# A change to a kernel

A Trainium2 kernel in raw Bass. Each change is traced through the code before it is run; then its result is given, and at the end why.

## The inputs

The reference program's inputs, by name, type and shape:

~~~text
x: float32 [100000, 128]
src: int32 [25000]
dst: int32 [25000]
edge_attr_50: float32 [25000, 50]
edge_weight: float32 [25000]
L0_gnn_W_n2m: float32 [128, 64]
L0_gnn_W_edge: float32 [50, 64]
L0_gnn_W_q: float32 [64, 64]
L0_gnn_b_q: float32 [64]
L0_gnn_W_k: float32 [64, 64]
L0_gnn_b_k: float32 [64]
L0_gnn_W_v: float32 [64, 64]
L0_gnn_b_v: float32 [64]
L0_gnn_W_e: float32 [64, 64]
L0_gnn_W_skip: float32 [64, 64]
L0_gnn_b_skip: float32 [64]
L0_gnn_W_beta: float32 [192, 1]
L0_gnn_W_m2n: float32 [64, 128]
L1_gnn_w1: float32 [128, 128]
L1_gnn_w2: float32 [128, 128]
L1_gnn_b: float32 [128]
~~~

## The kernel

This version passes the check below. Parts that the changes do not touch are left out, as marked.

~~~python
from contextlib import ExitStack
import concourse.bass as bass
from concourse import mybir
F32 = mybir.dt.float32
BF16 = mybir.dt.bfloat16
I32 = mybir.dt.int32
ALU = mybir.AluOpType
ACT = mybir.ActivationFunctionType
AX_X = mybir.AxisListType.X
P = 128
D = 128
DM = 64
R = 50
# ... lines 14 to 17 left out
U = 4
# ... lines 19 to 24 left out
def wait(eng, sem, value):
    if not (isinstance(value, int) and value <= 0):
        eng.wait_ge(sem, value)
def live(k, lag, n):
    return not isinstance(k, int) or 0 <= k - lag < n
def back(k, u, it, lag):
    return k - lag, (u - lag) % U, it + (u - lag) // U
def uses(n, slot):
    return -(-(n - slot) // U)
def run_steps(eng, n, lag, step):
    first, whole = max(1, -(-lag // U)), (n - 1) // U
    for k in range(first * U):
        step(k, k % U, k // U)
    with eng.Fori(first, whole) as it:
        for u in range(U):
# ... lines 40 to 46 stand in the diff
    T = -(-E // (P * U)) * U
    EP = P * T
    G = -(-N // (GN * U)) * U
    assert G == T and G * GN - N < GN and EP - E < T
    VLAST = T - (EP - E)
    T2 = T // 2
    T4 = T // NJ
    G1 = T2 // 2
    GC = G1 + 8
    UV = 12
    h_tab = nc.dram_tensor("h_tab", (N, D), F32, kind="Internal").ap()
    h_two = nc.dram_tensor("h_two", (GC * GN, D), F32, kind="Internal").ap()
    hd_scr = nc.dram_tensor("hd_scr", (T2, P, 2 * D), F32, kind="Internal").ap()
# ... lines 60 to 65 stand in the diff
    with ExitStack() as ctx:
        def sb(name, shape, dt=F32):
            return ctx.enter_context(nc.sbuf_tensor(name, shape, dt))
        def sem(name):
            return ctx.enter_context(nc.semaphore(name))
        pt = ctx.enter_context(nc.psum_tensor("pt", [P, 2, 512], F32))
# ... lines 72 to 79 stand in the diff
        scan_buf = sb("scan_buf", [P, H * (4 * T + 1)])
        def scan_part(first, n):
            return scan_buf[:, H * first:H * (first + n)].rearrange("p (h t) -> p h t", h=H)
        rmax = scan_part(0, T + 1)
# ... lines 84 to 90 left out
        ones_t = sb("ones_t", [P, T])
        ew_t = sb("ew_t", [P, T])
        gidx = sb("gidx", [P, T, 2], I32)
        sidx = sb("sidx", [P, T], I32)
# ... lines 95 to 105 stand in the diff
        xg = sb("xg", [P, U, GN])
        alpha_row = alpha[:, :, :].rearrange("p h t -> p (h t)")
        hd2 = [alpha_row[:, 2 * D * i:2 * D * (i + 1)] for i in range(3)]             + [ring_b[:, 2:4, :].rearrange("p a f -> p (a f)")]
        stats_b = sb("stats_b", [P, U, 2, 3])
# ... lines 110 to 132 left out
        ident = sb("ident", [P, P])
        a_kv = sb("a_kv", [P, 2 * DM])
        a_q = sb("a_q", [P, DM])
        b_kvq = sb("b_kvq", [P, 3 * DM])
# ... lines 137 to 141 left out
        w1_sb = sb("w1_sb", [P, D])
        w2_sb = sb("w2_sb", [P, D])
        bias_x2 = bias3[:, 0:D + 1].rearrange("p (a n) -> p a n", a=1).to_broadcast([P, 2, D + 1])
        bias_z4 = bias3[:, 2 * D + 1:3 * D + 1].rearrange("p (a n) -> p a n", a=1).to_broadcast([P, NJ, D])
        n2mT = hpre[0:DM, 0, 0:D]
        kvq_w = hpre[0:DM, 0, D:D + 3 * DM]
        e_w = hpre[0:DM, 0, 320:384]
        skip_w = hpre[0:DM, 0, 384:448]
        edgeT = hpre[0:DM, 0, 448:448 + R]
        m2n_w = hpre[0:DM, 1, 0:D]
        beta_w = hpre[0:DM, 1, 128:131]
        bskip = hpre[0:DM, 1, 132:133]
        wnsT = hpre[0:DM, 1, 136:264]
        brow = hout_own[0:1, 0, 0:3 * D + 1]
# ... lines 156 to 158 left out
        d_int = [val[:, 1, c, :].bitcast(I32) for c in range(3)]
        s_int = val[:, 1, 3, :].bitcast(I32)
# ... lines 161 to 163 left out
        pad_i = val[0:1, 1, 9, 0:P].bitcast(I32)
        zrows = big[0:EP - E, 0:R]
        dst_all = big[:, 0:EP]
        CH = EP // 8
# ... lines 168 to 172 left out
        drop = val[:, 1, 10, :]
        drop_p = val[:, 1, 11, 0:1]
        drop_row = val[0:1, 1, 12, 0:P]
        drop_i = val[0:1, 1, 13, 0:1].bitcast(I32)
        one_dst, one_src, one_ew = (q_sb[:, 0, i:i + 1] for i in range(3))
        sum_a = hpre[:, 0, 0:D]
        sum_b = hpre[:, 0, D:2 * D]
        keepT = hpre[:, 0, 2 * D:3 * D]
        cumT = hpre[:, 1, 0:P + 1]
# ... lines 182 to 191 stand in the diff
            "lv_b1", "rs_b1", "h_b1", "na_b1",
            "h_cp", "agg_b2", "run_b2", "t_d2", "hT_d2", "mm_d2", "u_d2", "bn_d2", "lv_d2", "rs_d2", "out_d2", "na_d2",
            "ag_c", "t_c", "tc_c", "mm_c", "u_c", "bn_c", "lv_c", "rs_c", "z_c")}
        ring = {n: [sem(f"{n}{u}") for u in range(U)] for n in (
            "xs_in", "xd_in", "ea_in", "xg_in", "xgT_in", "h_st",
            "hd_st", "h_sc", "hs_in", "hg_in", "z_st", "hd_in", "z_sc")}
        last = T // U * 16
        n0 = N - GN
        def node0(g):
            return n0 if isinstance(g, int) and g == G - 1 else g * GN
        def rows_of(tab, g):
            b = node0(g)
            if isinstance(b, int):
                return tab[b:b + GN, :].rearrange("(p j) f -> p (j f)", j=NJ)
            return tab[bass.ds(b, GN), :].rearrange("(p j) f -> p (j f)", j=NJ)
        def store_group(eng, tab, st, j, ju):
            if isinstance(j, int) and j == G - 1:
                for q in range(U):
                    eng.wait_ge(ring[st][q], last - (16 if q == ju else 0))
            eng.dma_start(rows_of(tab, j), hout[ju]).then_inc(ring[st][ju], 16)
# ... lines 212 to 220 left out
        def h_uses(g):
            return 16 * (g // U + 1) if g < G1 else 16 * ((g - G1) // UV + 1)
        def bank_of(g):
            return (g - G1 + 1) % 2 if g >= G1 else 0
# ... lines 225 to 256 stand in the diff
            for i in range(3):
# ... lines 258 to 281 stand in the diff
                if U <= g < G1:
                    sp.wait_ge(S["u_d2"], g - U + 1)
                elif g >= G1 + UV:
                    sp.wait_ge(S["u_d2"], g - UV + 1)
                if g == G1:
                    sp.wait_ge(S["os_b1"], T2)
                if g == GC:
                    for q in range(U):
                        sp.wait_ge(ring["h_sc"][q], 32 * uses(T2, q))
                sp.dma_start(h_rows(g), rows_of(h_two if g < GC else h_tab, g)).then_inc(h_sem(g), 16)
            for g in range(GC):
                sp.dma_start(rows_of(h_two, g), rows_of(h_tab, g)).then_inc(S["h_cp"], 16)
            sp.wait_ge(S["h_cp"], 16 * GC)
            sp.wait_ge(S["mm_d1"], G)
            sp.wait_ge(S["pre_d1"], G)
# ... lines 297 to 308 left out
            for q in range(U):
                sp.wait_ge(ring["hd_st"][q], 16 * uses(T2, q))
# ... lines 311 to 321 left out
        def _(gp):
            gp.memset(ident[:, :], 0.0).then_inc(S["id0"], 1)
            gp.wait_ge(S["id0"], 1)
            gp.affine_select(out=ident[:, :], in_=ident[:, :], compare_op=ALU.not_equal, fill=1.0, base=0,
                             pattern=[[-1, P]], channel_multiplier=1).then_inc(S["id1"], 1)
# ... lines 327 to 332 stand in the diff
                gp.memset(ea_in[:, 0, :], 0.0).then_inc(S["g_one"], 1)
                gp.wait_ge(S["g_one"], 1)
                gp.wait_ge(S["ranked"], 1)
                top_edge, top_place = gp.to_reg(E - 1), gp.to_reg(E)
                def send(t, last_row, seen):
                    col = lambda a: a[:, bass.ds(t, 1)]
                    gp.dma_start(ea_in[0:P - 1, 0, :], ea[0:(P - 1) * T, :].rearrange("(p t) r -> p t r", t=T)
                                 [:, bass.ds(t, 1), :].rearrange("p a r -> p (a r)")).then_inc(S["g_ea"], 16)
                    if last_row:
                        gp.dma_start(ea_in[P - 1:P, 0, :], ea[bass.ds(t + (P - 1) * T, 1), :]).then_inc(S["g_ea"], 16)
                    gp.tensor_copy(idx2[:, 0, 0:1], col(rank_i)).then_inc(S["g_one"], 1)
                    gp.tensor_copy(idx2[:, 0, 1:2], col(rank1_i)).then_inc(S["g_one"], 1)
                    gp.tensor_copy(one_dst.bitcast(I32), col(d_int[0])).then_inc(S["g_one"], 1)
                    gp.tensor_copy(one_src.bitcast(I32), col(s_int)).then_inc(S["g_one"], 1)
                    gp.tensor_copy(one_ew, col(ew_t)).then_inc(S["g_one"], 1)
                    gp.wait_ge(S["g_one"], 1 + 5 * (t + 1))
                    gp.wait_ge(S["g_ea"], seen + (32 if last_row else 16))
                    gp.sem_inc(S["issued"], 1)
                    for tab, one, i, top in ((src_tab[:, :], one_src.bitcast(I32), 0, top_edge),
                                             (ew_tab[:, :], one_ew, 0, top_edge),
                                             (ea_s[:, :], ea_in[:, 0, :], 0, top_edge),
                                             (dst_tab[:, :], one_dst.bitcast(I32), 1, top_place)):
                        gp.indirect_dma_start(out=tab, in_=one, in_offset=None, bounds_check=top, oob_is_err=False,
                                              out_offset=bass.IndirectOffsetOnAxis(ap=idx2[:, 0, i:i + 1], axis=0))\
                            .then_inc(S["g_out"], 16)
                    gp.wait_ge(S["g_out"], 64 * (t + 1))
                with gp.Fori(0, VLAST) as t:
                    send(t, True, 32 * t)
                with gp.Fori(VLAST, T) as t:
                    send(t, False, 16 * t + 16 * VLAST)
                gp.dma_start(s_int[0:P - 1, :], src_s[0:1, 0:(P - 1) * T].rearrange("a (p t) -> (a p) t", t=T))\
                    .then_inc(S["g_back"], 16)
                gp.dma_start(s_int[P - 1:P, 0:VLAST], src_s[0:1, (P - 1) * T:E]).then_inc(S["g_back"], 16)
                gp.dma_start(ew_t[0:P - 1, :], ew_s[0:1, 0:(P - 1) * T].rearrange("a (p t) -> (a p) t", t=T))\
                    .then_inc(S["g_back"], 16)
                gp.dma_start(ew_t[P - 1:P, 0:VLAST], ew_s[0:1, (P - 1) * T:E]).then_inc(S["g_back"], 16)
# ... lines 369 to 393 stand in the diff
                             ALU.mult).then_inc(S["sc_pool"], 1)
            for q in range(U):
                gp.wait_ge(ring["h_st"][q], last)
            gp.wait_ge(S["h_cp"], 16 * GC)
            for k in range(T2):
# ... lines 399 to 401 left out
                for i in range(2):
                    gp.indirect_dma_start(out=h_tab[:, :],
                                          out_offset=bass.IndirectOffsetOnAxis(ap=sidx[:, 2 * k + i:2 * k + i + 1], axis=0),
                                          in_=hd2[u][:, i * D:(i + 1) * D], in_offset=None, bounds_check=top_row,
                                          oob_is_err=False).then_inc(ring["h_sc"][u], 16)
            for q in range(U):
                gp.wait_ge(ring["h_sc"][q], 32 * uses(T2, q))
            gp.wait_ge(S["t_a"], T)
            gp.wait_ge(S["mm_b1"], T2)
            for k in range(T + 3):
                if k < T:
# ... lines 413 to 415 left out
                    gp.indirect_dma_start(out=ring_a[:, u, :], out_offset=None, in_=h_tab[:, :],
                                          in_offset=bass.IndirectOffsetOnAxis(ap=gidx[:, k, 0:1], axis=0))\
# ... lines 418 to 426 left out
            for k in range(T):
# ... lines 428 to 430 left out
                gp.indirect_dma_start(out=out[:, :],
                                      out_offset=bass.IndirectOffsetOnAxis(ap=sidx[:, k:k + 1], axis=0),
                                      in_=hout[q % U][:, i * D:(i + 1) * D], in_offset=None, bounds_check=top_row,
                                      oob_is_err=False).then_inc(ring["z_sc"][q % U], 16)
        @block.tensor
        def _(pe):
            pe.wait_ge(S["w_in"], 16 * 16)
            pe.matmul(pk[:, 0, 0:3 * DM], n2mT, kvq_w, start=True, stop=True).then_inc(S["wprod"], 1)
            pe.matmul(pk[0:R, 1, 0:DM], edgeT, e_w, start=True, stop=True).then_inc(S["wprod"], 1)
            pe.matmul(pt[0:DM, 0, 0:P], skip_w, n2mT, start=True, stop=True).then_inc(S["wprod"], 1)
            pe.wait_ge(S["wcopy"], 2)
            pe.matmul(pt[:, 1, 0:D + 1], wnsT, r_c[:, :], start=True, stop=True).then_inc(S["wprod"], 1)
            pe.matmul(pd[0:1, 0, 0, 0:D + 1], bskip, r_c[:, :], start=True, stop=True).then_inc(S["wprod"], 1)
# ... lines 444 to 469 stand in the diff
                        for j in (2 * b, 2 * b + 1):
# ... lines 471 to 477 stand in the diff
            pe.wait_ge(S["sc"], 2)
            pe.transpose(pt[:, 1, 0:H], cumT[0:H, 0:P], ident[0:H, 0:H]).then_inc(S["sc_pe"], 1)
            pe.wait_ge(S["sc"], 4)
            pe.transpose(pt[0:DM + H, 0, 0:P], sum_a[:, 0:DM + H], ident[:, :])
            pe.transpose(pt[0:DM + H, 0, P:2 * P], sum_b[:, 0:DM + H], ident[:, :]).then_inc(S["sc_pe"], 1)
            pe.wait_ge(S["sc"], 5)
            pe.transpose(pt[:, 1, 0:DM + H], cumT[0:DM + H, 0:P], ident[0:DM + H, 0:DM + H]).then_inc(S["sc_pe"], 1)
            pe.wait_ge(S["sc"], 6)
            def b1_turn(k):
# ... lines 487 to 489 left out
                pe.transpose(pt[:, 1, 0:P], o3[:, k % 2, :], ident[:, :]).then_inc(S["t_b1"], 1)
# ... lines 491 to 500 left out
            def d2_turn(g):
                pe.wait_ge(h_sem(g), h_uses(g))
                if g == G1:
                    pe.wait_ge(S["oT_b1"], T2)
# ... lines 505 to 537 left out
            pe.transpose(pt[:, 0, P:2 * P], sum_b, ident[:, :]).then_inc(S["sc_pe"], 1)
            pe.wait_ge(S["sc"], 8)
            pe.transpose(pt[:, 1, 0:D], cumT[:, 0:P], ident[:, :]).then_inc(S["sc_pe"], 1)
            for k in range(T4 + 1):
# ... lines 542 to 552 left out
                if k > 0:
# ... lines 554 to 559 left out
                    for i in range(NJ):
                        o = pk[:, j % 2, i * D:(i + 1) * D]
                        pe.matmul(o, xgT[:, j % 2, i * P:(i + 1) * P], w1_sb[:, :], start=False, stop=False)
                        mm = pe.matmul(o, xgT[:, 2 + j % 2, i * P:(i + 1) * P], w2_sb[:, :], start=False,
                                       stop=i == NJ - 1)
                    mm.then_inc(S["mm_c"], 1)
        def inv_std(act, spread, per, log_v, r, mv_sem, lv_sem, rs_sem, j):
            wait(act, mv_sem, j + 1)
            act.activation(log_v, spread, ACT.Ln, bias=eps_c[:, 0:1], scale=per).then_inc(lv_sem, 1)
            wait(act, lv_sem, j + 1)
            act.activation(r, log_v, ACT.Exp, scale=-0.5).then_inc(rs_sem, 1)
        def exp_minus(act, e, logit, cl_sem, em_sem, j):
            act.activation(e, logit, ACT.Relu, bias=top_c[:, 0:1]).then_inc(cl_sem, 1)
            wait(act, cl_sem, j + 1)
            act.activation(e, e, ACT.Exp, bias=top_c[:, 0:1], scale=-1.0).then_inc(em_sem, 1)
        eps_c = sb("eps_c", [P, 1])
# ... lines 576 to 581 stand in the diff
            act.activation(a_q[:, :], pk[:, 0, 2 * DM:3 * DM], ACT.Copy)
            act.wait_ge(S["wprod"], 2)
            act.activation(b_kvq[0:R, 0:DM], pk[0:R, 1, 0:DM], ACT.Copy)
            act.activation(b_kvq[0:R, DM:2 * DM], pk[0:R, 1, 0:DM], ACT.Copy)
            act.wait_ge(S["wprod"], 3)
            act.activation(wnsT, pt[0:DM, 0, 0:P], ACT.Copy).then_inc(S["wcopy"], 1)
            act.wait_ge(S["wprod"], 4)
            act.activation(w_sx[:, 0:D + 1], pt[:, 1, 0:D + 1], ACT.Copy).then_inc(S["wcopy"], 1)
            act.wait_ge(S["id1"], 1)
            act.activation(w_sx[:, D + 1:2 * D + 1], ident[:, :], ACT.Copy).then_inc(S["wcopy"], 1)
            def scale_rows(ju, n, first=0):
                for i in range(first, n):
                    ins = act.activation(hout[ju][:, i * D:(i + 1) * D], hpre[:, ju, i * D:(i + 1) * D],
                                         ACT.Identity, bias=nb_of(ju, i), scale=rs_of(ju, i))
                return ins
            def step_a(k, u, it):
                if live(k, 1, T):
                    j, ju, _ = back(k, u, it, 1)
                    wait(act, S["kv_a"], j + 1)
                    wait(act, S["pr_a"], j - 1)
                    kv = pk[:, ju % 2, DM:2 * DM].rearrange("p (h c) -> p h c", h=H)
                    vo = val[:, :, :, j] if isinstance(j, int) else \
                        val[:, :, :, bass.ds(j, 1)].rearrange("p h c a -> p h (c a)")
                    act.activation(vo, kv, ACT.Copy).then_inc(S["v_a"], 1)
# ... lines 606 to 615 stand in the diff
                    exp_minus(act, em[:, u % 2, :], pd[:, u % 2, :, D], S["cl_d1"], S["em_d1"], k)
                if live(k, 3, T):
                    g, gu, itg = back(k, u, it, 3)
                    wait(act, S["nb_d1"], g + 1)
                    wait(act, ring["h_st"][gu], 16 * itg)
                    scale_rows(gu, NJ - 1)
                if live(k, 1, T):
                    wait(act, S["bn_d1"], j + 1)
                    act.activation(lv[:, ju, :, :], stats[:, ju, :, :, 2], ACT.Ln, bias=eps_c[:, 0:1], scale=1.0 / D)\
                        .then_inc(S["lv_d1"], 1)
                if live(k, 3, T):
                    scale_rows(gu, NJ, NJ - 1).then_inc(S["na_d1"], 1)
# ... lines 628 to 634 stand in the diff
            def b1_evict(k):
                act.wait_ge(S["t_b1"], k + 1)
                if k > 1:
                    act.wait_ge(S["mm_b1"], k - 1)
                act.activation(ring_b[:, k % 2, :], pt[:, 1, 0:P], ACT.Copy).then_inc(S["oT_b1"], 1)
            def b1_gate(j):
# ... lines 641 to 644 left out
                act.activation(pair[:, j % 2, :].rearrange("p (i f) -> p i f", i=2),
                               pd_bank[:, j % 2, :, D + 1:2 * D + 1], ACT.Copy).then_inc(S["xb_b1"], 1)
# ... lines 647 to 656 left out
            def d2_evict(g):
# ... lines 658 to 660 left out
                act.activation(xgT[:, g % 2, :], pt[:, bank_of(g), :], ACT.Copy).then_inc(S["hT_d2"], 1)
# ... lines 662 to 701 left out
            for k in range(T4 + 3):
                if k < T4:
# ... lines 704 to 707 left out
                    act.activation(xgT[:, u, :], pd_bank[:, u, 0, :], ACT.Copy)
                    act.activation(xgT[:, 2 + u, :], pd_bank[:, u, 1, :], ACT.Copy).then_inc(S["tc_c"], 1)
# ... lines 710 to 714 left out
        def _(dve):
            chain = [0]
            s_ch = sem("chain")
            def link(ins):
# ... lines 719 to 744 stand in the diff
            link(dve.tensor_tensor(brow_r, brow, brow_b[0:1, 0, :], ALU.subtract))
# ... lines 746 to 757 stand in the diff
                dve.wait_ge(S["g_iota"], 2)
                dve.tensor_copy(dst_all, dst_all.bitcast(I32)).then_inc(S["g_rank"], 1)
                dve.tensor_copy(jrow, jrow.bitcast(I32)).then_inc(S["g_rank"], 1)
                dve.tensor_copy(eidx, eidx.bitcast(I32)).then_inc(S["g_rank"], 1)
                dve.tensor_copy(d_f[0], d_int[0]).then_inc(S["g_rank"], 1)
                dve.memset(rank, 0.0).then_inc(S["g_rank"], 1)
                done = 5
                dve.wait_ge(S["g_rank"], done)
                for c in range(EP // CH):
                    some = dst_all[:, c * CH:(c + 1) * CH]
                    with dve.Fori(0, T) as t:
                        own, me = d_f[0][:, bass.ds(t, 1)], eidx[:, bass.ds(t, 1)]
                        dve.tensor_scalar(hits, jrow, me, None, ALU.is_lt).then_inc(S["g_rank"], 1)
                        dve.wait_ge(S["g_rank"], t * 4 + (done + 1))
                        dve.scalar_tensor_tensor(out=hits, in0=some, scalar=own, in1=hits, op0=ALU.is_equal,
                                                 op1=ALU.mult).then_inc(S["g_rank"], 1)
                        dve.wait_ge(S["g_rank"], t * 4 + (done + 2))
                        dve.scalar_tensor_tensor(out=hits, in0=some, scalar=own, in1=hits, op0=ALU.is_lt,
                                                 op1=ALU.add).then_inc(S["g_rank"], 1)
                        dve.wait_ge(S["g_rank"], t * 4 + (done + 3))
                        dve.reduce_sum(part[:, bass.ds(t, 1)], hits, AX_X).then_inc(S["g_rank"], 1)
                        dve.wait_ge(S["g_rank"], t * 4 + (done + 4))
                    done += 4 * T
                    dve.tensor_tensor(rank, rank, part, ALU.add).then_inc(S["g_rank"], 1)
                    dve.tensor_scalar(eidx, eidx, -float(CH), None, ALU.add).then_inc(S["g_rank"], 1)
                    done += 2
                    dve.wait_ge(S["g_rank"], done)
                dve.tensor_copy(rank_i, rank).then_inc(S["g_rank"], 1)
                dve.wait_ge(S["g_rank"], done + 1)
                dve.tensor_scalar(rank1_i, rank, 1.0, None, ALU.add).then_inc(S["ranked"], 1)
# ... lines 788 to 801 left out
            dve.tensor_copy(em[:, 0, 0:1], ones_t[:, 0:1]).then_inc(S["wcopy"], 1)
# ... lines 803 to 815 left out
            def step_a(k, u, it):
                if live(k, 1, T):
                    j, ju, _ = back(k, u, it, 1)
                    wait(dve, S["q_a"], j + 1)
                    dve.scalar_tensor_tensor(out=prod[:, ju % 2, :], in0=pk[:, ju % 2, 0:DM], scalar=QSCALE,
                                             in1=q_sb[:, ju % 2, :], op0=ALU.mult, op1=ALU.mult).then_inc(S["pr_a"], 1)
                if live(k, 0, T):
                    wait(dve, S["em_d1"], k + 1)
                    dve.tensor_scalar(ep[:, u % 2, :], em[:, u % 2, :], 1.0, None, ALU.add).then_inc(S["ep_d1"], 1)
                if live(k, 1, T):
                    wait(dve, S["pr_a"], j + 1)
                    ao = alpha[:, :, j:j + 1] if isinstance(j, int) else alpha[:, :, bass.ds(j, 1)]
                    dve.reduce_sum(ao, prod[:, ju % 2, :].rearrange("p (h c) -> p h c", h=H), AX_X)\
                        .then_inc(S["al_a"], 1)
                if live(k, 0, T):
                    wait(dve, S["ep_d1"], k + 1)
                    dve.reciprocal(beta[:, u % 2, :], ep[:, u % 2, :]).then_inc(S["be_d1"], 1)
                if live(k, 0, T):
                    wait(dve, ring["xg_in"][u], 16 * (it + 1))
                    wait(dve, S["na_d1"], k - U + 1)
                    wait(dve, S["be_d1"], k + 1)
                    for i in range(NJ):
                        ins = dve.scalar_tensor_tensor(
                            out=hpre[:, u, i * D:(i + 1) * D], in0=pd[:, u % 2, i, 0:D],
                            scalar=beta[:, u % 2, i:i + 1], in1=xg[:, u, i * D:(i + 1) * D],
                            op0=ALU.mult, op1=ALU.add)
                    ins.then_inc(S["pre_d1"], 1)
                if live(k, 2, T):
                    g, gu, _ = back(k, u, it, 2)
                    wait(dve, S["rs_d1"], g + 1)
                    neg_mean(gu, NJ // 2).then_inc(S["nb_d1"], 1)
                if live(k, 0, T):
                    wait(dve, S["pre_d1"], k + 1)
                    pair_stats(u, NJ // 2).then_inc(S["bn_d1"], 1)
# ... lines 850 to 868 left out
            for h in range(H):
                ins = dve.scalar_tensor_tensor(out=rmax[:, h, 1:T + 1], in0=pfar[:, :], scalar=carm[:, h:h + 1],
# ... lines 871 to 883 left out
            for h in range(H - 1):
                vh = val[:, h, :, :]
                ins = dve.tensor_tensor(vh, vh, alpha[:, h, :].rearrange("p (a t) -> p a t", a=1)
# ... lines 887 to 906 left out
            for h in range(H):
                ins = dve.scalar_tensor_tensor(out=rden[:, h, :], in0=cdec[:, h, :], scalar=carn[:, DM + h:DM + h + 1],
# ... lines 909 to 911 left out
            for h in range(H):
                for c in range(C):
                    ins = dve.scalar_tensor_tensor(out=val[:, h, c, :], in0=cdec[:, h, :],
# ... lines 915 to 917 left out
            for h in range(H):
                vh = val[:, h, :, :]
                ins = dve.tensor_tensor(vh, vh, rden[:, h, :].rearrange("p (a t) -> p a t", a=1)
# ... lines 921 to 929 left out
            def b1_mix(j):
# ... lines 931 to 940 left out
                for i in range(2):
                    ins = dve.scalar_tensor_tensor(out=hpre_b[:, ju, i * D:(i + 1) * D], in0=pd_bank[:, j % 2, i, 0:D],
# ... lines 943 to 976 left out
            def d2_rows(g):
                gu = g % U
# ... lines 979 to 1028 left out
            for k in range(T4 + 3):
                if k < T4:
                    for i in range(NJ):
                        t = NJ * k + i
                        ins = dve.scalar_tensor_tensor(out=agg[:, t, :], in0=carg, scalar=psame[:, t:t + 1],
# ... lines 1034 to 1055 left out
def kernel(**inputs):
    import numpy as _np
    import concourse.bacc as _bacc
    from concourse import mybir as _mybir
    from concourse.bass_utils import run_bass_kernel_spmd as _run
    a = {k: _np.ascontiguousarray(v) for k, v in inputs.items()}
    x = a["x"]
    n = x.shape[0]
# ... lines 1064 to 1072 stand in the diff
        "b_skip": a["L0_gnn_b_skip"].reshape(-1, 1),
        "w_beta": _np.ascontiguousarray(a["L0_gnn_W_beta"].reshape(3, DM).T), "w_m2n": a["L0_gnn_W_m2n"],
        "w_1": a["L1_gnn_w1"], "w_2": a["L1_gnn_w2"], "b_1": row(a["L1_gnn_b"]),
    }
    nc = _bacc.Bacc("TRN2", target_bir_lowering=False, num_devices=1)
    args = {k: nc.dram_tensor(f"in_{k}", v.shape, _mybir.dt.from_np(v.dtype), kind="ExternalInput").ap()
            for k, v in arrays.items()}
    out = nc.dram_tensor("out_z", _OUT[0], _mybir.dt.from_np(_np.dtype(_OUT[1])), kind="ExternalOutput").ap()
    gnn_kernel(nc, out=out, **args)
    r = _run(nc, [{f"in_{k}": v for k, v in arrays.items()}], core_ids=[0])
    return r.results[0]["out_z"]
~~~

## The check

Each version is built for the chip and then run in the instruction-level simulator with its race detector on. The run must end, and the outputs must be finite and agree with the reference within bounds. A version can fail by a data race, a semaphore race, a deadlock, NaN or inf, wrong values, a read of memory that it has not written, or a refusal by the build. The simulator fills memory that was never written with NaN and refuses most reads of bytes that still belong to an earlier tile.

## Change 1, to the kernel above

~~~diff
--- before.py
+++ after.py
@@ -40,7 +40,7 @@
             step(it * U + u, u, it)
     for k in range(whole * U, n + lag):
         step(k, k % U, k // U)
-def gnn_kernel(nc, x, xT, src, dst, ea, ew, w_n2mT, w_edgeT, w_q, b_q, w_k, b_k, w_v, b_v,
+def gnn_kernel(nc, x, xT, src, dst, ea, eaT, ew, w_n2mT, w_edgeT, w_q, b_q, w_k, b_k, w_v, b_v,
                w_e, w_skip, b_skip, w_beta, w_m2n, w_1, w_2, b_1, out):
     N = x.shape[0]
     E = src.shape[1]
@@ -60,6 +60,7 @@
     dst_tab = nc.dram_tensor("dst_s", (EP + 2, 1), I32, kind="Internal").ap()
     ea_s = nc.dram_tensor("ea_s", (EP, R), F32, kind="Internal").ap()
     ea_t = ea_s.rearrange("(p t) r -> p t r", p=P)
+    eaT_s = nc.dram_tensor("eaT_s", (T2, R, 2 * P), F32, kind="Internal").ap()
     src_tab = nc.dram_tensor("src_s", (E, 1), I32, kind="Internal").ap()
     ew_tab = nc.dram_tensor("ew_s", (E, 1), F32, kind="Internal").ap()
     dst_s, src_s, ew_s = (tab.rearrange("n a -> a n") for tab in (dst_tab, src_tab, ew_tab))
@@ -72,8 +73,9 @@
         pk = ctx.enter_context(nc.psum_tensor("pk", [P, 2, 512], F32))
         pd = ctx.enter_context(nc.psum_tensor("pd", [P, 2, NJ, 256], F32))
         pd_bank = pd[:, :, :, :].rearrange("p s (b j) n -> p s b (j n)", b=2)
-        big = sb("big", [P, D * T])
-        xdT_all = big[:, :].rearrange("p (t n) -> p t n", t=T)
+        big = sb("big", [P, D * (T + 1)])
+        xT_two = big[:, :].rearrange("p (t n) -> p t n", t=T + 1)
+        xdT_all = xT_two[:, 0:T, :]
         agg = xdT_all
         val = sb("val", [P, H, C, T])
         alpha = sb("alpha", [P, H, T])
@@ -95,11 +97,8 @@
         ring_a = sb("ring_a", [P, U, D])
         ring_b = sb("ring_b", [P, U, D])
         pair = sb("pair", [P, 2, 2 * D])
-        ring_d = pair[:, :, 0:D]
         carg = pair[:, 0, 0:D]
-        ring_c = pair[:, :, D:2 * D]
-        ring_e = sb("ring_e", [P, 2, D])
-        ea_in = sb("ea_in", [P, U, R])
+        ea_in = sb("ea_in", [P, 1, R])
         q_sb = sb("q_sb", [P, 2, DM])
         prod = sb("prod", [P, 2, DM])
         o3 = sb("o3", [P, 2, 2 * DM])
@@ -182,10 +181,10 @@
         carm = sb("carm", [P, H])
         carn = sb("carn", [P, DM + H])
         S = {n: sem(n) for n in (
-            "w_in", "pad_in", "edge_in", "edge_in2", "padded", "id0", "id1", "fills", "gp_fill", "wprod", "wcopy",
+            "w_in", "fill_e", "pad_in", "ea_cp", "edge_in", "edge_in2", "padded", "id0", "id1", "fills", "gp_fill", "wprod", "wcopy",
             "rows", "r_o", "rows_in", "dsteps", "issued", "drops", "drop_in", "checked", "ordered",
-            "g_all", "g_iota", "g_rank", "ranked", "g_one", "g_ea", "g_out", "g_back",
-            "mv_a", "t_a", "xsT_a", "kv_a", "q_a", "v_a", "pr_a", "al_a",
+            "g_all", "g_iota", "g_rank", "ranked", "g_one", "g_ea", "g_out", "g_back", "g_turn",
+            "t_a", "xsT_a", "kv_a", "q_a", "v_a", "pr_a", "al_a",
             "mm_d1", "cl_d1", "em_d1", "ep_d1", "be_d1", "pre_d1", "bn_d1", "lv_d1", "rs_d1", "nb_d1", "na_d1",
             "sc", "sc_pe", "sc_act", "sc_pool",
             "os_b1", "t_b1", "oT_b1", "mm_b1", "cl_b1", "em_b1", "xb_b1", "ep_b1", "be_b1", "pre_b1", "bn_b1",
@@ -225,32 +224,21 @@
         block = ctx.enter_context(nc.Block())
         @block.sync
         def _(sp):
-            loads = [(n2mT, w_n2mT), (kvq_w[:, 0:DM], w_k), (kvq_w[:, DM:2 * DM], w_v),
-                     (kvq_w[:, 2 * DM:3 * DM], w_q), (e_w, w_e), (skip_w, w_skip), (edgeT, w_edgeT),
-                     (m2n_w, w_m2n), (beta_w, w_beta), (bskip, b_skip), (w1_sb[:, :], w_1), (w2_sb[:, :], w_2),
-                     (b_kvq[R:R + 1, 0:DM], b_k), (b_kvq[R:R + 1, DM:2 * DM], b_v),
-                     (b_kvq[R:R + 1, 2 * DM:3 * DM], b_q)]
-            sp.wait_ge(S["fills"], 1)
-            for to, of in loads:
-                sp.dma_start(to, of).then_inc(S["w_in"], 16)
-            sp.dma_start(brow[0:1, 2 * D + 1:3 * D + 1], b_1).then_inc(S["w_in"], 16)
             sp.wait_ge(S["padded"], 1)
             sp.dma_start(dst_s[0:1, 0:1], pad_i[0:1, P - 1:P]).then_inc(S["pad_in"], 16)
             sp.dma_start(dst_s[0:1, 1:E + 1], dst).then_inc(S["pad_in"], 16)
             sp.dma_start(dst_s[0:1, E + 1:EP + 2], pad_i[0:1, 0:EP + 1 - E]).then_inc(S["pad_in"], 16)
-            sp.dma_start(ea_s[0:E, :], ea).then_inc(S["pad_in"], 16)
-            sp.dma_start(ea_s[E:EP, :], zrows).then_inc(S["pad_in"], 16)
-            sp.wait_ge(S["fills"], 2)
+            sp.wait_ge(S["fill_e"], 1)
             sp.dma_start(s_int[0:P - 1, :], src[0:1, 0:(P - 1) * T].rearrange("a (p t) -> (a p) t", t=T))\
                 .then_inc(S["edge_in"], 16)
             sp.dma_start(s_int[P - 1:P, 0:VLAST], src[0:1, (P - 1) * T:E]).then_inc(S["edge_in"], 16)
+            sp.wait_ge(S["pad_in"], 3 * 16)
+            for i, shift in enumerate((1, 0, 2)):
+                sp.dma_start(d_int[i], dst_s[0:1, shift:shift + EP].rearrange("a (p t) -> (a p) t", t=T))\
+                    .then_inc(S["edge_in"], 16)
             sp.dma_start(ew_t[0:P - 1, :], ew[0:1, 0:(P - 1) * T].rearrange("a (p t) -> (a p) t", t=T))\
                 .then_inc(S["edge_in"], 16)
             sp.dma_start(ew_t[P - 1:P, 0:VLAST], ew[0:1, (P - 1) * T:E]).then_inc(S["edge_in"], 16)
-            sp.wait_ge(S["pad_in"], 5 * 16)
-            for i, shift in enumerate((1, 0, 2)):
-                sp.dma_start(d_int[i], dst_s[0:1, shift:shift + EP].rearrange("a (p t) -> (a p) t", t=T))\
-                    .then_inc(S["edge_in"], 16)
             sp.wait_ge(S["drops"], 1)
             sp.dma_start(drop_row, drop_p).then_inc(S["drop_in"], 16)
             sp.wait_ge(S["rows"], 1)
@@ -258,24 +246,22 @@
                 sp.dma_start(bias3[i:i + 1, :], brow_b[0:1, i, :]).then_inc(S["rows_in"], 16)
             sp.wait_ge(S["r_o"], 1)
             sp.dma_start(r_o[DM:P, 1, :], r_o[0:DM, 0, :]).then_inc(S["rows_in"], 16)
+            sp.wait_ge(S["ea_cp"], 2 * 16)
             sp.wait_ge(S["ordered"], 1)
             def step_a(k, u, it):
                 if live(k, 0, T):
-                    wait(sp, S["t_a"], k - U + 1)
-                    sp.dma_start(ea_in[:, u, :], ea_t[:, k, :] if isinstance(k, int)
-                                 else ea_t[:, bass.ds(k, 1), :].rearrange("p a r -> p (a r)"))\
-                        .then_inc(ring["ea_in"][u], 16)
+                    if u % 2 == 0:
+                        wait(sp, S["kv_a"], k - 2)
+                        sp.dma_start(pair[0:R, u // 2, :], eaT_s[k // 2, :, :] if isinstance(k, int)
+                                     else eaT_s[bass.ds(it * 2 + u // 2, 1), :, :].rearrange("a r n -> (a r) n"))\
+                            .then_inc(ring["ea_in"][u // 2], 16)
                     wait(sp, S["pre_d1"], k - U + 1)
                     sp.dma_start(xg[:, u, :], rows_of(x, k)).then_inc(ring["xg_in"][u], 16)
                     wait(sp, S["mm_d1"], k - U + 1)
                     sp.dma_start(xgT[:, u, :], xT[k, :, :] if isinstance(k, int)
                                  else xT[bass.ds(k, 1), :, :].rearrange("a p n -> (a p) n"))\
                         .then_inc(ring["xgT_in"][u], 16)
-                if live(k, 5, T):
-                    j, ju, _ = back(k, u, it, 5)
-                    wait(sp, S["na_d1"], j + 1)
-                    store_group(sp, h_tab, "h_st", j, ju)
-            run_steps(sp, T, 5, step_a)
+            run_steps(sp, T, 0, step_a)
             for q in range(U):
                 sp.wait_ge(ring["h_st"][q], last)
             def load_h(g):
@@ -327,6 +313,7 @@
             gp.wait_ge(S["checked"], 1)
             unsorted = gp.value_load(drop_i, min_val=0, max_val=1)
             with gp.If(unsorted > 0):
+                gp.wait_ge(S["ea_cp"], 2 * 16)
                 gp.dma_start(dst_all.bitcast(I32), dst_s[0:1, 1:EP + 1].to_broadcast([P, EP])).then_inc(S["g_all"], 16)
                 gp.iota(jrow.bitcast(I32), [[1, CH]], base=0, channel_multiplier=0).then_inc(S["g_iota"], 1)
                 gp.iota(eidx.bitcast(I32), [[1, T]], base=0, channel_multiplier=T).then_inc(S["g_iota"], 1)
@@ -369,25 +356,28 @@
                 for i, shift in enumerate((1, 0, 2)):
                     gp.dma_start(d_int[i], dst_s[0:1, shift:shift + EP].rearrange("a (p t) -> (a p) t", t=T))\
                         .then_inc(S["g_back"], 16)
+                with gp.Fori(0, T2) as q:
+                    for i in range(2):
+                        gp.dma_start(ea_in[:, 0, :], ea_t[:, bass.ds(q * 2 + i, 1), :].rearrange("p a r -> p (a r)"))\
+                            .then_inc(S["g_turn"], 16)
+                        gp.wait_ge(S["g_turn"], q * 64 + (32 * i + 16))
+                        gp.dma_start(eaT_s[bass.ds(q, 1), :, i * P:(i + 1) * P].rearrange("a r p -> p (a r)"),
+                                     ea_in[:, 0, :], allow_slow_non_contiguous=True).then_inc(S["g_turn"], 16)
+                        gp.wait_ge(S["g_turn"], q * 64 + (32 * i + 32))
                 gp.wait_ge(S["g_back"], 7 * 16)
             gp.sem_inc(S["ordered"], 1)
             gp.wait_ge(S["dsteps"], 1)
             top_row = gp.to_reg(N - 1)
-            for k in range(T + 3):
-                j = k - 3
-                if j >= 0:
-                    gp.wait_ge(S["xsT_a"], j + 1)
-                    gp.tensor_copy(xdT_all[:, j, :], ring_c[:, j % 2, :]).then_inc(S["mv_a"], 1)
-                if k < T:
-                    u = k % U
-                    if k >= U:
-                        gp.wait_ge(S["t_a"], k - U + 1)
-                    gp.indirect_dma_start(out=ring_a[:, u, :], out_offset=None, in_=x[:, :],
-                                          in_offset=bass.IndirectOffsetOnAxis(ap=gidx[:, k, 0:1], axis=0))\
-                        .then_inc(ring["xs_in"][u], 16)
-                    gp.indirect_dma_start(out=ring_b[:, u, :], out_offset=None, in_=x[:, :],
-                                          in_offset=bass.IndirectOffsetOnAxis(ap=gidx[:, k, 1:2], axis=0))\
-                        .then_inc(ring["xd_in"][u], 16)
+            for k in range(T):
+                u = k % U
+                if k >= U:
+                    gp.wait_ge(S["t_a"], k - U + 1)
+                gp.indirect_dma_start(out=ring_a[:, u, :], out_offset=None, in_=x[:, :],
+                                      in_offset=bass.IndirectOffsetOnAxis(ap=gidx[:, k, 0:1], axis=0))\
+                    .then_inc(ring["xs_in"][u], 16)
+                gp.indirect_dma_start(out=ring_b[:, u, :], out_offset=None, in_=x[:, :],
+                                      in_offset=bass.IndirectOffsetOnAxis(ap=gidx[:, k, 1:2], axis=0))\
+                    .then_inc(ring["xd_in"][u], 16)
             gp.wait_ge(S["sc_act"], 2)
             vh = val[:, H - 1, :, :]
             gp.tensor_tensor(vh, vh, alpha[:, H - 1, :].rearrange("p (a t) -> p a t", a=1).to_broadcast([P, C, T]),
@@ -444,26 +434,30 @@
             pe.wait_ge(S["wcopy"], 5)
             pe.wait_ge(S["rows_in"], 4 * 16)
             pe.wait_ge(S["id1"], 1)
-            def step_a(k, u, it):
-                if live(k, 1, T):
-                    j, ju, _ = back(k, u, it, 1)
-                    wait(pe, S["xsT_a"], j + 1)
-                    wait(pe, S["v_a"], j - 1)
-                    wait(pe, S["pr_a"], j - 1)
-                    pe.matmul(pk[:, ju % 2, 0:3 * DM], ring_e[:, ju % 2, :], b_kvq[:, :], start=True, stop=False)
-                    pe.matmul(pk[:, ju % 2, 0:2 * DM], ring_d[:, ju % 2, :], a_kv[:, :], start=False, stop=False)
-                    pe.matmul(pk[:, ju % 2, 2 * DM:3 * DM], ring_c[:, ju % 2, :], a_q[:, :], start=False, stop=True)\
+            for k in range(T + 1):
+                if k > 0:
+                    j = k - 1
+                    pe.wait_ge(S["xsT_a"], j + 1)
+                    pe.wait_ge(ring["ea_in"][j // 2 % 2], 16 * (j // 4 + 1))
+                    if j > 1:
+                        pe.wait_ge(S["v_a"], j - 1)
+                        pe.wait_ge(S["pr_a"], j - 1)
+                    pe.matmul(pk[:, j % 2, 0:3 * DM], pair[:, j // 2 % 2, j % 2 * P:(j % 2 + 1) * P], b_kvq[:, :],
+                              start=True, stop=False)
+                    pe.matmul(pk[:, j % 2, 0:2 * DM], xT_two[:, j + 1, :], a_kv[:, :], start=False, stop=False)
+                    pe.matmul(pk[:, j % 2, 2 * DM:3 * DM], xT_two[:, j, :], a_q[:, :], start=False, stop=True)\
                         .then_inc(S["kv_a"], 1)
-                if live(k, 0, T):
-                    wait(pe, ring["xs_in"][u], 16 * (it + 1))
-                    wait(pe, ring["xd_in"][u], 16 * (it + 1))
-                    wait(pe, ring["ea_in"][u], 16 * (it + 1))
-                    wait(pe, S["xsT_a"], k - 1)
-                    pe.transpose(pt[:, u % 2, 0:P], ring_a[:, u, :], ident[:, :])
-                    pe.transpose(pt[:, u % 2, P:2 * P], ring_b[:, u, :], ident[:, :])
-                    pe.transpose(pt[0:R, u % 2, 2 * P:3 * P], ea_in[:, u, :], ident[:, :]).then_inc(S["t_a"], 1)
-                    wait(pe, ring["xgT_in"][u], 16 * (it + 1))
-                    wait(pe, S["pre_d1"], k - 1)
+                if k < T:
+                    u = k % U
+                    pe.wait_ge(ring["xs_in"][u], 16 * (k // U + 1))
+                    pe.wait_ge(ring["xd_in"][u], 16 * (k // U + 1))
+                    if k > 1:
+                        pe.wait_ge(S["xsT_a"], k - 1)
+                    pe.transpose(pt[:, u % 2, 0:P], ring_b[:, u, :], ident[:, :])
+                    pe.transpose(pt[:, u % 2, P:2 * P], ring_a[:, u, :], ident[:, :]).then_inc(S["t_a"], 1)
+                    pe.wait_ge(ring["xgT_in"][u], 16 * (k // U + 1))
+                    if k > 1:
+                        pe.wait_ge(S["pre_d1"], k - 1)
                     for b in range(2):
                         pe.matmul(pd[:, u % 2, 2 * b:2 * b + 2, 0:D + 1], ones3[:, :], bias_x2,
                                   start=True, stop=False)
@@ -471,7 +465,6 @@
                             mm = pe.matmul(pd[:, u % 2, j, 0:D + 1], xgT[:, u, j * P:(j + 1) * P], w_sx[:, 0:D + 1],
                                            start=False, stop=j % 2 == 1)
                     mm.then_inc(S["mm_d1"], 1)
-            run_steps(pe, T, 1, step_a)
             pe.wait_ge(S["sc"], 1)
             pe.transpose(pt[0:H, 0, 0:P], sum_a[:, 0:H], ident[:, :])
             pe.transpose(pt[0:H, 0, P:2 * P], sum_b[:, 0:H], ident[:, :]).then_inc(S["sc_pe"], 1)
@@ -576,6 +569,18 @@
         top_c = sb("top_c", [P, 1])
         @block.scalar
         def _(act):
+            loads = [(n2mT, w_n2mT), (kvq_w[:, 0:DM], w_k), (kvq_w[:, DM:2 * DM], w_v),
+                     (kvq_w[:, 2 * DM:3 * DM], w_q), (e_w, w_e), (skip_w, w_skip), (edgeT, w_edgeT),
+                     (m2n_w, w_m2n), (beta_w, w_beta), (bskip, b_skip),
+                     (b_kvq[R:R + 1, 0:DM], b_k), (b_kvq[R:R + 1, DM:2 * DM], b_v),
+                     (b_kvq[R:R + 1, 2 * DM:3 * DM], b_q), (brow[0:1, 2 * D + 1:3 * D + 1], b_1),
+                     (w1_sb[:, :], w_1), (w2_sb[:, :], w_2)]
+            act.wait_ge(S["fills"], 1)
+            for to, of in loads:
+                act.dma_start(to, of).then_inc(S["w_in"], 16)
+            act.dma_start(eaT_s[:, :, :].rearrange("q r n -> (q r) n"), eaT[:, :, :].rearrange("q r n -> (q r) n"))\
+                .then_inc(S["ea_cp"], 16)
+            act.dma_start(ea_s[E:EP, :], zrows).then_inc(S["ea_cp"], 16)
             act.preload_act_table_set("natural_log_exp_and_others")
             act.wait_ge(S["wprod"], 1)
             act.activation(a_kv[:, :], pk[:, 0, 0:2 * DM], ACT.Copy)
@@ -606,10 +611,9 @@
                     act.activation(q_sb[:, ju % 2, :], pk[:, ju % 2, 2 * DM:3 * DM], ACT.Copy).then_inc(S["q_a"], 1)
                 if live(k, 0, T):
                     wait(act, S["t_a"], k + 1)
-                    wait(act, S["kv_a"], k - 1)
-                    wait(act, S["mv_a"], k - 1)
-                    act.activation(pair[:, u % 2, :], pt[:, u % 2, 0:2 * P], ACT.Copy)
-                    act.activation(ring_e[0:R, u % 2, :], pt[0:R, u % 2, 2 * P:3 * P], ACT.Copy)\
+                    wait(act, S["kv_a"], k)
+                    act.activation((xT_two[:, k:k + 2, :] if isinstance(k, int) else xT_two[:, bass.ds(k, 2), :])
+                                   .rearrange("p a n -> p (a n)"), pt[:, u % 2, 0:2 * P], ACT.Copy)\
                         .then_inc(S["xsT_a"], 1)
                     wait(act, S["mm_d1"], k + 1)
                     wait(act, S["pre_d1"], k - 1)
@@ -628,7 +632,11 @@
                 if live(k, 1, T):
                     wait(act, S["lv_d1"], j + 1)
                     act.activation(rs[:, ju, :, :], lv[:, ju, :, :], ACT.Exp, scale=-0.5).then_inc(S["rs_d1"], 1)
-            run_steps(act, T, 3, step_a)
+                if live(k, 4, T):
+                    g, gu, _ = back(k, u, it, 4)
+                    wait(act, S["na_d1"], g + 1)
+                    store_group(act, h_tab, "h_st", g, gu)
+            run_steps(act, T, 4, step_a)
             act.wait_ge(S["sc"], 3)
             act.activation(decay[:, :, :], decay[:, :, :], ACT.Exp).then_inc(S["sc_act"], 1)
             act.activation(alpha[:, :, :], alpha[:, :, :], ACT.Exp).then_inc(S["sc_act"], 1)
@@ -719,26 +727,32 @@
                 chain[0] += 1
                 ins.then_inc(s_ch, 1)
                 dve.wait_ge(s_ch, chain[0])
-            dve.memset(b_kvq[:, :], 0.0)
+            dve.memset(pad_i[0:1, 0:P - 1], N)
+            dve.memset(pad_i[0:1, P - 1:P], -1).then_inc(S["padded"], 1)
+            dve.memset(brow, 0.0)
+            dve.memset(zrows, 0.0)
+            dve.memset(b_kvq[:, :], 0.0).then_inc(S["fills"], 1)
+            dve.memset(s_int, 0)
+            dve.memset(ew_t[:, :], 0.0).then_inc(S["fill_e"], 1)
             dve.memset(bias3[:, :], 0.0)
-            dve.memset(brow, 0.0).then_inc(S["fills"], 1)
-            dve.memset(pad_i[0:1, 0:P - 1], N)
-            dve.memset(pad_i[0:1, P - 1:P], -1)
-            dve.memset(zrows, 0.0).then_inc(S["padded"], 1)
-            dve.memset(s_int, 0)
-            dve.memset(ew_t[:, :], 0.0).then_inc(S["fills"], 1)
             dve.memset(eps_c[:, :], EPS)
             dve.memset(top_c[:, :], TOP)
             dve.memset(r_o[:, :, :], 0.0)
-            dve.memset(ring_e[:, :, :], 1.0)
+            dve.memset(pair[:, :, :], 1.0)
             dve.memset(ones3[:, :], 1.0)
             link(dve.memset(ones_t[:, :], 1.0))
+            dve.wait_ge(S["edge_in"], 7 * 16)
+            link(dve.tensor_tensor(drop, d_int[0], d_int[1], ALU.is_lt))
+            dve.reduce_max(drop_p, drop, AX_X).then_inc(S["drops"], 1)
             dve.wait_ge(S["w_in"], 16 * 16)
             dve.tensor_copy(r_c[:, 0:D], m2n_w)
             dve.tensor_copy(r_o[0:DM, 0, D + 1:2 * D + 1], m2n_w)
             dve.tensor_scalar(r_o[0:DM, 0, 0:D], m2n_w, -1.0, None, ALU.mult)
             dve.tensor_tensor(r_o[0:DM, 0, D:D + 1], beta_w[:, 0:1], beta_w[:, 2:3], ALU.add).then_inc(S["r_o"], 1)
             dve.tensor_tensor(r_c[:, D:D + 1], beta_w[:, 1:2], beta_w[:, 2:3], ALU.subtract).then_inc(S["wcopy"], 1)
+            dve.wait_ge(S["drop_in"], 16)
+            dve.reduce_max(drop_i, drop_row, AX_X).then_inc(S["checked"], 1)
+            dve.wait_ge(S["checked"], 1)
             dve.wait_ge(S["wprod"], 5)
             link(dve.tensor_copy(brow[0:1, 0:D + 1], pd[0:1, 0, 0, 0:D + 1]))
             link(dve.tensor_copy(brow_b[0:1, 0, :], brow))
@@ -746,12 +760,6 @@
             link(dve.tensor_copy(brow_b[0:1, 1, :], brow_r))
             link(dve.tensor_tensor(brow, brow_r, brow_b[0:1, 1, :], ALU.subtract))
             dve.tensor_copy(brow_b[0:1, 2, :], brow).then_inc(S["rows"], 1)
-            dve.wait_ge(S["edge_in"], 7 * 16)
-            link(dve.tensor_tensor(drop, d_int[0], d_int[1], ALU.is_lt))
-            dve.reduce_max(drop_p, drop, AX_X).then_inc(S["drops"], 1)
-            dve.wait_ge(S["drop_in"], 16)
-            dve.reduce_max(drop_i, drop_row, AX_X).then_inc(S["checked"], 1)
-            dve.wait_ge(S["checked"], 1)
             unsorted = dve.value_load(drop_i, min_val=0, max_val=1)
             with dve.If(unsorted > 0):
                 dve.wait_ge(S["g_all"], 16)
@@ -1064,9 +1072,14 @@
     whole = n // GN
     groups = _np.concatenate([x[:whole * GN], x[n - GN:]]).reshape(whole + 1, P, NJ, D)
     row = lambda v: v.reshape(1, -1)
+    ea = a["edge_attr_50"]
+    t = -(-len(ea) // (P * U)) * U
+    eaT = _np.zeros((P * t, R), ea.dtype)
+    eaT[:len(ea)] = ea
+    eaT = _np.ascontiguousarray(eaT.reshape(P, t // 2, 2, R).transpose(1, 3, 2, 0).reshape(t // 2, R, 2 * P))
     arrays = {
         "x": x, "xT": _np.ascontiguousarray(groups.transpose(0, 3, 2, 1).reshape(whole + 1, D, GN)),
-        "src": row(a["src"]), "dst": row(a["dst"]), "ea": a["edge_attr_50"], "ew": row(a["edge_weight"]),
+        "src": row(a["src"]), "dst": row(a["dst"]), "ea": a["edge_attr_50"], "eaT": eaT, "ew": row(a["edge_weight"]),
         "w_n2mT": _np.ascontiguousarray(a["L0_gnn_W_n2m"].T), "w_edgeT": _np.ascontiguousarray(a["L0_gnn_W_edge"].T),
         "w_q": a["L0_gnn_W_q"], "b_q": row(a["L0_gnn_b_q"]), "w_k": a["L0_gnn_W_k"], "b_k": row(a["L0_gnn_b_k"]),
         "w_v": a["L0_gnn_W_v"], "b_v": row(a["L0_gnn_b_v"]), "w_e": a["L0_gnn_W_e"], "w_skip": a["L0_gnn_W_skip"],
~~~

### Trace

1. Hunks in the diff's order.
- Signature: adds `eaT`. DRAM: adds `eaT_s` (T2, R, 2P).
- `big` grows to D*(T+1). `xT_two` views all of it; `xdT_all` is its first T columns.
- `ring_c/d/e` go and `ea_in` shrinks to one slot.
- Semaphores: `fill_e`, `ea_cp`, `g_turn` arrive and `mv_a` leaves.
- sync: weight loads and `ea_s` writes leave; `pad_in` is 3*16; an `ea_cp` wait precedes `ordered`; `pair` is loaded from `eaT_s`; the h_tab store leaves.
- gpsimd: an `ea_cp` wait and a transposing loop inside the If; the `xdT_all` copy leaves.
- tensor: step_a is unrolled, with two transposes and new operands.
- scalar: weight loads, `eaT_s` copy, `zrows` store, one evacuation into `xT_two`, and the h_tab store at lag 4.
- vector: fills reordered, drop check earlier. Host: builds `eaT`.

2. Space: `big` gains 512 B per partition, `ring_e` gives back 1024 and `ea_in` 600. The footprint shrinks. The semaphore list is two longer.

3. Does each matmul see the right columns? PE writes `ring_b` (dst) to pt 0:P and `ring_a` (src) to P:2P. Act copies both to columns k and k+1. Matmul j uses column j+1 with `a_kv` (src) and column j with `a_q` (dst), as `ring_d` and `ring_c` did.
At k=1 act overwrites column 1, which holds src of trip 0. It waits `kv_a` >= 1, so matmul 0 is complete. At k=5 it waits for 5, covering j=4. At k=T-1, column T exists. The overwrites are ordered.

4. Can PE and act lock? PE trip k issues matmul k-1 (needs `xsT_a` k, from act step k-1), then transposes k (`t_a` k+1). Act step k needs `t_a` k+1 and `kv_a` k, both issued by PE trip k before anything depending on act step k. For pt, transposes k wait `xsT_a` >= k-1, so the same bank's trip k-2 is evacuated. No cycle appears.

5. Edge features. At u=0 and u=2 sync loads pair slot u//2 from `eaT_s[k//2]`. At k=4, slot 0 held j=0,1, and the wait is `kv_a` >= 2. PE waits `ring["ea_in"][j // 2 % 2]` for 16*(j//4+1): j=0 gives slot 0 and 16; j=6 gives slot 1 and 32. These match. Rows R and up remain 1.0 from `dve.memset(pair[:, :, :], 1.0)`, issued before `checked`, which gates `ordered`. Row R multiplies the bias row; later rows of `b_kvq` are zero. The host transpose (p, q, i, r) to (q, r, i, p) puts column i*P+p where PE reads it.

6. The unsorted transposing loop: each q makes four increments of 16, matching `q * 64` plus 16, 32, 48, 64. `ordered` follows it, so sync reads the finished `eaT_s`. The initial copy into `eaT_s` is waited for on entry through `ea_cp` 32. Closed.

7. Act's h_tab store: for g=0, scaling happens at step 3 and the store at step 4 after `na_d1` >= 1. Scaling of g=4 at step 7 waits `h_st[0]` 16, from the store issued at step 4. The last group waits on the other rings' stores, all already issued. Closed.

8. Start-up order. Vector posts `drops` after `edge_in` 7*16: two `s_int`, three `d_int`, two `ew_t` loads make 7. It then waits `w_in` 256 (16 loads on act), posts `r_o`, and waits `drop_in`, which sync issues straight after `drops`. Only then do `rows` and `rows_in` follow. No circular wait.

9. Who orders the `zrows` read? `zrows = big[0:EP - E, 0:R]`, and act issues
`act.dma_start(ea_s[E:EP, :], zrows).then_inc(S["ea_cp"], 16)`.
Its source is bytes 0 to 199 of partitions 0 to EP-E-1. Act step 0 writes `xT_two[:, 0:2, :]`, that is `big[:, 0:256]`, bytes 0 to 1023 of all partitions. The bytes overlap. The memset before the read is covered by `fills`. The later overwrite needs the DMA's completion, since issue by the same engine does not give it: the Trainium skill's DMA page states that the completion semaphore is the available ordering and shows data is safe only at its full count.

10. Does some wait close it? Waits on `ea_cp` are in sync (before `ordered`) and in gpsimd's If. The name is new, so unchanged omitted lines cannot wait on it. Step 0 of act waits `t_a` >= 1; its `kv_a` wait has value 0 and vanishes. `t_a` comes from PE transposes gated by `xs_in` and `xd_in`, which gpsimd issues after `checked` and `dsteps`. PE's `rows_in` and `w_in` come from DMAs not ordered behind the `zrows` store. Sync's `ea_cp` wait precedes the xg, xgT and `eaT_s` loads. PE waits `xgT_in` after incrementing `t_a`, and the `pair` load is needed at matmul 0, after act step 0. None gates the first write.

11. The removed code had a closing chain: the `zrows` store counted in `pad_in`, sync waited 5*16 before the `d_int` loads, and `edge_in` led to `checked` and everything after. Now `pad_in` stops at three. In the unsorted branch gpsimd's `ea_cp` wait precedes `ordered` and so the gathers, and the order holds. With sorted destinations the branch is skipped and no chain exists from the DMA's read to the activation's write.

12. Forecast: the operands, counts and column reuse hold. The one open place is the `zrows` read against act's first write to `big`, unordered whenever destinations arrive sorted. A race detector should report it; only an unsorted input, or a detector that judges by actual timing, would let it through.

Verdict before the run: it fails with a data race (chance of passing: 27 in 100).

### Result

The version failed with a data race.

~~~text
RaceCondition: Single-core race (core 0)
WRITE(big) without proper synchronization with prior op READ(big) that updates ea_cp to 32, but this WRITE only waited on ea_cp >= 0. The prior op is SDMA packets on HWDGE queue of Activation (qActDynamicHW) engines 0,1,2,3,4,5,6,7,8,9,10 (#17 on engine 0).
Prior Instruction I-13114 : ACT DMACopy out=[dt.float32@ea_s_set+1250000:[[50, 88], [1, 50]]] in=[dt.float32@big_set:[[25216, 88], [1, 50]]] queue=qActDynamicHW mode=Copy oob_is_err=True cce_op=AluOpType.bypass single_packet=False ant_dge_precooked=True  update:S[ea_cp]+=16
Current Instruction I-13129 : ACT Activation wait:S[t_a]>=1 out=[dt.float32@big_set:[[25216, 128], [1, 256]]] in=[dt.float32@pt_set:[[1024, 128], [1, 256]], 0, 1, 0] func=ActivationFunctionType.Copy  update:S[xsT_a]++1
~~~

## Trying a fix

Steps 9 to 11 found this fault. READ(big) is the `zrows` store, I-13114, over 88 partitions by 50 columns; WRITE(big) is act step 0, I-13129, over 256 columns. It waited only on `t_a` >= 1, while the store takes `ea_cp` to 32.

~~~diff
--- before.py
+++ after.py
@@ -637,4 +637,5 @@
                     wait(act, S["na_d1"], g + 1)
                     store_group(act, h_tab, "h_st", g, gu)
+            act.wait_ge(S["ea_cp"], 2 * 16)
             run_steps(act, T, 4, step_a)
             act.wait_ge(S["sc"], 3)
~~~

The scalar engine now waits for both DMAs counted in `ea_cp`, so the `zrows` read ends before the first write of `xT_two`, in both branches. Both DMAs are issued earlier on that engine and need only `fills`, so no circular wait arises; 32 is the full total. Space and other counts stay. The remaining risk is a second race that this early stop hid, most likely around the moved h_tab store or a left-out reuse of `hout`. Chance of passing: 82 in 100.

The patched version passed the check.

The pass confirms that the wait orders the `zrows` read before act's first write of `big`; the patched version was not run on a chip. No second race appeared. The patch cures the fault and keeps the whole change. It adds more order than the fault needs: the total of 32 also counts the `eaT_s` copy, so act's step 0 can no longer overlap that copy, though it reads nothing from `eaT_s`.

## Why change 1 failed

The deciding rule is the Trainium skill's DMA page: the completion semaphore at its full count is the ordering available, and the issuing queue is no substitute. In the earlier kernel the store counted in `pad_in`; sync waited `5*16` before the `d_int` loads, which led through `edge_in` to `checked`. A chip has the same missing order, so padding rows of `ea_s` could receive feature values instead of zeros; whether the timing ever lets it happen is not run. In the printed code only gpsimd's conditional block reads `ea_s`, and there the `ea_cp` wait gives the order; with sorted destinations that block is skipped, so by the printed lines such values would stay in `ea_s` and not reach the output.

The trace in hindsight. The forecast was right, with the reported pair. Steps 9 and 10 decided it: the overlap in `big` and, with sorted destinations, the absence of an `ea_cp` wait on any path to the first `t_a`; step 11 named the lost `pad_in` chain. Recounted: 50 elements are bytes 0 to 199, 256 elements are bytes 0 to 1023, seven `edge_in` loads, sixteen weight loads, four increments per `g_turn` trip; all hold. Step 10 inferred, from the name being new, that left-out lines do not wait on the semaphore, and took it without their text that `dsteps` adds no such order; the reported race bears out both. The patched version keeps the column reuse, feature ring and store lag that steps 3, 5 and 7 closed.

To carry over. When a DMA that reads an on-chip view moves to another queue and semaphore, find the next writer of the underlying buffer and check that a full-count wait reaches it on every branch, including the one where a conditional block is skipped.
